# A change to a kernel

A Trainium2 kernel in raw Bass. Each change is traced through the code before it is run; then its result is given, and at the end why.

## The kernel

This version passes the check below. Parts that the changes do not touch are left out, as marked.

~~~python
from contextlib import ExitStack, contextmanager
import concourse.bass as bass
from concourse import mybir
F32 = mybir.dt.float32
I32 = mybir.dt.int32
BF16 = mybir.dt.bfloat16
ALU = mybir.AluOpType
ACT = mybir.ActivationFunctionType
AX = mybir.AxisListType.X
N = 3125
T = 25
P = N // T
D = 256
K2 = D // 128
# ... lines 15 to 22 left out
EPS = 1e-5
# ... lines 24 to 38 left out
def wide(a, p, k, n):
    return a.rearrange("p (a n) -> p a n", a=1).broadcast_to([p, k, n])
# ... lines 41 to 46 left out
    _, values = nc.values_load_multi_w_load_instructions(
        kmap[0:1, bass.ds(at, n)], engines=(engine,), min_val=0, max_val=keys - 1,
        skip_runtime_bounds_check_because="counting_sort makes keys of 0..keys-1")
# ... lines 50 to 62 left out
    for engine in (g.block.sync, g.block.scalar, g.block.tensor, g.block.vector):
        engine(leave)
def bufs(nc, ctx, tag):
    def sb(name, shape, dt=F32):
        return ctx.enter_context(nc.sbuf_tensor(f"{tag}_{name}", shape, dt))
    def ps(name, shape, dt=F32):
        return ctx.enter_context(nc.psum_tensor(f"{tag}_{name}", shape, dt))
    def sem(name):
        return ctx.enter_context(nc.semaphore(f"{tag}_{name}"))
    return sb, ps, sem
def constants(nc, g):
    with ExitStack() as ctx:
        sb, ps, sem = bufs(nc, ctx, "const")
        filled, shaped = sem("filled"), sem("shaped")
        block = ctx.enter_context(stage(nc, g))
# ... lines 78 to 94 left out
        def _(dve):
            nc.vector.memset(g.ones[:, :], 1.0)
            nc.vector.memset(g.zeros[:, :], 0.0)
            nc.vector.memset(g.XN[96:128, :, :], 0.0)
def clear_semaphores(nc, g, wait=None):
# ... lines 100 to 102 left out
        def _(sp):
            if wait is not None:
                wait(sp)
            for first in (s for s in free if s - 1 not in free):
                last = next(s for s in range(first, free[-1] + 1) if s + 1 not in free)
                sp.sem_clear(range(first, last + 1))
    cleared = 4 * g.phase
    @g.block.gpsimd
    def _(pool):
        pool.wait_ge(g.phase_done, cleared)
class Norm:
    DVE_TILES = T // 2 + 1
    def __init__(self, nc, sb, sem, src, dst):
        self.nc, self.src, self.dst = nc, src, dst
        self.st = sb("st", [128, T, 6])
        self.mean, self.spread, self.var, self.std, self.rstd, self.shift = (
            sb(n, [128, T]) for n in ("mean", "spread", "var", "std", "rstd", "shift"))
        self.var_ready, self.std_ready, self.shift_ready, self.by_dve, self.by_act = (
            sem(n) for n in ("var_ready", "std_ready", "shift_ready", "by_dve", "by_act"))
    def start_dve(self, dve, taken=False):
        nc, st, mean, spread, var = self.nc, self.st, self.mean, self.spread, self.var
# ... lines 124 to 159 left out
        sb, ps, sem = bufs(nc, ctx, tag)
        norm = Norm(nc, sb, sem, src, dst)
        block = ctx.enter_context(stage(nc, g))
        @block.vector
        def _(dve):
            norm.start_dve(dve)
            for t in range(norm.DVE_TILES):
                norm.tile_dve(t)
        @block.scalar
        def _(act):
            norm.start_act(act)
            for t in range(norm.DVE_TILES, T):
                norm.tile_act(t)
def linear(nc, g, tag, src, width, w_dram, bias_dram, nout, finish, prepare=None, turn=None, table=None,
# ... lines 174 to 176 left out
    SKEW, BANKS, PLACES = 2, 3, 4
    with ExitStack() as ctx:
        sb, ps, sem = bufs(nc, ctx, tag)
        in_sbuf = w_dram.shape[0] == 128 and len(w_dram.shape) == 3
        w = w_dram if in_sbuf else sb("w", [128, nk, nout])
        bias = sb("bias", [128, nout]) if bias_dram is not None else None
        function, scale_dram, shift_dram = turn or (ACT.Copy, None, None)
        columns = sb("columns", [128, 2, nk]) if turn else None
        xT = sb("xT", [128, PLACES, nk, P])
# ... lines 186 to 188 left out
        turned, turn_read, multiplied, put_away = (sem(m) for m in ("turned", "turn_read", "multiplied", "put_away"))
        stored = sem("stored")
        norm = Norm(nc, sb, sem, norm_of, src) if norm_of is not None else None
        block = ctx.enter_context(stage(nc, g))
# ... lines 193 to 277 left out
        sb, ps, sem = bufs(nc, ctx, tag)
# ... lines 279 to 283 left out
        block = ctx.enter_context(stage(nc, g))
# ... lines 285 to 325 left out
        def _(pool):
            if beside is not None:
                pool.wait_ge(hot_made, 1)
                beside(pool)
        @block.tensor
        def _(pe):
            pe.wait_ge(counted, 1)
            nc.tensor.matmul(pE[0:p, 0:keys], g.tri[0:p, 0:p], total[0:p], start=True, stop=True)
            nc.tensor.matmul(pC[0:p, 0:keys], g.ones[0:p, 0:p], total[0:p], start=True,
                             stop=True).then_inc(summed, 1)
# ... lines 336 to 356 left out
    def _(pool):
        for w in range(NW):
            add_window(nc, g, pool, w, e)
        pool.wait_ge(g.counts_added, 16 * (EC + 1))
# ... lines 361 to 372 left out
    sb, ps, sem = bufs(nc, ctx, "edges")
# ... lines 374 to 380 left out
    cleared, loaded, blank, striped, x_loaded = (sem(m) for m in ("cleared", "loaded", "blank", "striped", "x_loaded"))
    ids_ready, ids_turned, digits_made, digits_stored = (
        sem(m) for m in ("ids_ready", "ids_turned", "digits_made", "digits_stored"))
# ... lines 384 to 387 left out
        psb, pps, _ = bufs(nc, passing, "cells")
# ... lines 389 to 428 left out
            def _(act):
                act.wait_ge(striped, 1)
                act.wait_ge(loaded, 96)
                for j in range(T):
                    if j == FIRST_FILLS:
                        act.wait_ge(digits_stored, 16 * DIGITS)
                    act.dma_start(g.count_cells[j * 128:(j + 1) * 128, :],
                                  e.stripe[:, MIDDLE - j * P:MIDDLE - j * P + N]).then_inc(g.counts_filled, 16)
            @block.tensor
            def _(pe):
                pe.wait_ge(ids_ready, 1)
                for c in range(ET // NT):
                    last = nc.tensor.transpose(pturn[0:NT, c, :], g.cell_id[:, c * NT:(c + 1) * NT], g.ident[:, :])
                last.then_inc(ids_turned, 1)
# ... lines 443 to 524 left out
        sb, ps, sem = bufs(nc, ctx, "same")
# ... lines 526 to 529 left out
        self.weight = sb("weight", [128, WT])
        self.later, self.ident, self.nothing = (sb(m, [128, 128], BF16) for m in ("later", "ident", "nothing"))
        self.scores = ps("scores", [128, self.SCORES, WT * 128])
        self.totals = ps("totals", [128, 2, 512])
        self.loaded = [sem(f"loaded{j}") for j in range(self.RING)]
# ... lines 535 to 570 left out
        last = nc.tensor.matmul(self.scores[:, k % self.SCORES, n:n + 128], self.ident[:, :], self.later[:, :],
                                start=False, stop=True)
# ... lines 573 to 615 left out
        sb, ps, sem = bufs(nc, ctx, "deg")
# ... lines 617 to 624 left out
            def _(sp):
                same.load(sp)
# ... lines 627 to 654 left out
            def _(act):
                for k in range(ET):
                    same.compare(act, k)
# ... lines 658 to 694 left out
            def _(act):
                act.wait_ge(d1, 1)
                nc.scalar.activation(g.dinv1[0:P], g.dinv1[0:P], ACT.Sqrt).then_inc(d2, 1)
                nc.scalar.activation(g.dinv2[0:P], g.dinv2[0:P], ACT.Sqrt).then_inc(d2, 1)
# ... lines 699 to 708 left out
    def _(pool):
        for t in range(first * WT, min(last * WT, EC + 1)):
            add_weight(nc, g, pool, t)
        if last == NW:
            pool.wait_ge(g.weights_added, 16 * (EC + 1))
# ... lines 714 to 716 left out
        sb, ps, sem = bufs(nc, ctx, tag)
# ... lines 718 to 723 left out
        before = [g.count(j, 16 * (ST // R)) - 16 * (ST // R) for j in range(R)]
        block = ctx.enter_context(stage(nc, g))
        @block.sync
        def _(sp):
            for load in loads:
                load(sp)
        @block.scalar
        def _(act):
            nc.scalar.copy(idx[:, :], g.slots[:, 0:ST, field]).then_inc(staged, 1)
# ... lines 733 to 776 left out
def store(nc, g, tag, dram, src, width, done=None, value=16):
    with ExitStack() as ctx:
        stored = done or ctx.enter_context(nc.semaphore(f"{tag}_stored"))
        block = ctx.enter_context(stage(nc, g))
        @block.sync
        def _(sp):
            sp.dma_start(dram.rearrange("(p t) d -> p t d", p=P), src[0:P, :, 0:width]).then_inc(stored, 16)
            sp.wait_ge(stored, value)
def layer0_gnn(nc, g, a, e, XS):
    with ExitStack() as ctx:
        sb, ps, sem = bufs(nc, ctx, "l0g")
# ... lines 788 to 795 left out
            def _(sp):
                sp.dma_start(w[:, :, 0:D], a["L0_gnn_weight"].rearrange("(k p) n -> p k n", p=128)).then_inc(w_loaded, 16)
                sp.dma_start(att[:, 0, :], a["L0_gnn_attn_l"].rearrange("h d -> (h d)").partition_broadcast(128)).then_inc(w_loaded, 16)
                sp.dma_start(att[:, 1, :], a["L0_gnn_attn_r"].rearrange("h d -> (h d)").partition_broadcast(128)).then_inc(w_loaded, 16)
            @block.vector
            def _(dve):
                dve.wait_ge(w_loaded, 48)
                for k, out in ((0, wl[:, :, :]), (1, w[:, :, D:D + 4])):
                    nc.vector.tensor_tensor(turned_att[:, :, :], w[:, :, 0:D], wide(att[:, k, :], 128, K2, D), ALU.mult)
                    dve.drain()
                    nc.vector.tensor_reduce(out, turned_att[:, :, :].rearrange("p k (h d) -> p k h d", h=4), AX, ALU.add)
                    dve.drain()
                dve.wait_ge(e.gathered, e.all_gathered)
        def put(dve, i, product, bias):
            return nc.vector.tensor_copy(row(XT, i), product)
# ... lines 811 to 848 left out
            def _(act):
                act.wait_ge(centred, 1)
                nc.scalar.activation(AL[0:P], AL[0:P], ACT.Exp).then_inc(powers, 1)
# ... lines 852 to 855 left out
        sb, ps, sem = bufs(nc, ctx, "f0")
# ... lines 857 to 867 left out
            loaded, spread, made = sem1("loaded"), sem1("spread"), sem1("made")
            block = sub.enter_context(stage(nc, g))
            @block.sync
            def _(sp):
                sp.dma_start(wxT[:, :, :], a["L0_ffn_W_x"].rearrange("(h c) d -> c h d", c=64)).then_inc(loaded, 16)
                sp.dma_start(wsl[:, :], a["L0_ffn_W_slice"]).then_inc(loaded, 16)
                with nc.allow_non_contiguous_dma("a few hundred values"):
                    sp.dma_start(bx[:, :], a["L0_ffn_b_x"].rearrange("(h c) -> c h", c=64)).then_inc(loaded, 16)
                sp.dma_start(bsl[:, :], a["L0_ffn_b_slice"].partition_broadcast(128)).then_inc(loaded, 16)
                sp.dma_start(temp[:, :], a["L0_ffn_temperature"].rearrange("a h b c -> (a h b c)").partition_broadcast(128)).then_inc(loaded, 16)
                sp.wait_ge(loaded, 80)
# ... lines 879 to 907 left out
        def put(dve, i, product, bias):
            return nc.vector.tensor_tensor(row(SW, i), product, bxs[0:P, :], ALU.add)
# ... lines 910 to 934 left out
            def _(act):
                for c in range(T // G):
                    sw, _ = group(c)
                    act.wait_ge(centred, c + 1)
                    nc.scalar.activation(sw, sw, ACT.Exp).then_inc(powers, 1)
# ... lines 940 to 949 left out
                def _(act):
                    for t in range(T):
                        if t >= G:
                            act.wait_ge(used, t - G + 1)
                        nc.scalar.copy(xs[0:P, t % G, :], SW[0:P, t, :]).then_inc(staged, 1)
# ... lines 955 to 986 left out
        sb, ps, sem = bufs(nc, ctx, "sa")
# ... lines 988 to 997 left out
        loaded, pe_done, dve_done, act_done, moved = (sem(m) for m in ("loaded", "pe_done", "dve_done", "act_done", "moved"))
        block = ctx.enter_context(stage(nc, g))
# ... lines 1000 to 1044 left out
        def _(act):
            act.wait_ge(dve_done, 5)
            nc.scalar.activation(att[:, :, :], att[:, :, :], ACT.Exp, scale=64 ** -0.5).then_inc(act_done, 1)
# ... lines 1048 to 1094 left out
def layer1_gnn(nc, g, a, sort):
# ... lines 1096 to 1099 left out
    with ExitStack() as ctx:
        sb, ps, sem = bufs(nc, ctx, "g1")
# ... lines 1102 to 1109 left out
        loaded = [sem(f"loaded{j}") for j in range(BLOCKS)]
        sort.rooms(ctx)
        w_loaded, summed, acc_read, u_ready, turned, turn_read = (
            sem(m) for m in ("w_loaded", "summed", "acc_read", "u_ready", "turned", "turn_read"))
        made, made_read, third_ready, fourth_ready = (sem(m) for m in ("made", "made_read", "third_ready", "fourth_ready"))
        block = ctx.enter_context(stage(nc, g))
# ... lines 1116 to 1131 left out
        def _(pe):
            def turn(p, j):
                m = TURN[p] + j
                pe.wait_ge(u_ready, m + 1)
                if m >= 2:
                    pe.wait_ge(turn_read, m - 1)
                nc.tensor.transpose(psT[0:WIDTH[p], m % 2, 0:P], u[0:P, m % 2, 0:WIDTH[p]], g.ident[0:P, 0:P]).then_inc(turned, 1)
            def multiply(p, j):
                m = TURN[p] + j
                out, w, rows = {0: (64, w2, 128), 2: (128, w3, 64), 3: (D, w4, 128)}[p]
                pe.wait_ge(turn_read, m + 1)
                if m >= 2:
                    pe.wait_ge(made_read, m - 1)
                nc.tensor.matmul(psL[0:P, m % 2, 0:out], uT[0:rows, m % 2, :], w[0:rows, :], start=True, stop=True).then_inc(made, 1)
# ... lines 1146 to 1229 left out
class EdgeSort:
    TOTALS, OFFSETS, RANKS, ROWS = 2, 9, 12, 39
    def __init__(self, nc, g, ctx):
        sb, ps, sem = bufs(nc, ctx, "sort")
        self.nc, self.g = nc, g
        self.rec, self.row = sb("rec", [128, ET, 4]), sb("row", [128, ET], I32)
        self.cleared, self.loaded, self.blank, self.filled, self.counted, self.summed, self.placed = (
            sem(m) for m in ("cleared", "loaded", "blank", "filled", "counted", "summed", "placed"))
        self.scattered = g.scattered
    def rooms(self, sub):
        sb, ps, _ = bufs(self.nc, sub, "sort")
# ... lines 1241 to 1248 left out
    def load(self, sp, a):
        g, loaded = self.g, self.loaded
        sp.wait_ge(self.cleared, 3)
        load_edges(self.nc, g, "sort", sp, self.raw, (a["src"], a["dst"], a["edge_type_8"]), loaded)
        weight = a["edge_weight"]
# ... lines 1254 to 1356 left out
    def scatter(self, multiplied):
# ... lines 1358 to 1360 left out
        def _(pool):
            pool.wait_ge(self.filled, 16)
            pool.wait_ge(self.placed, 1)
            pool.wait_ge(g.phase_done, linear_done)
            for c in range(ET):
                if c and c % AT_ONCE == 0:
                    pool.wait_ge(self.scattered, 16 * c)
                    pool.wait_ge(multiplied, c // AT_ONCE)
# ... lines 1369 to 1375 stand in the diff
        H6, H7 = sb("H6", [128, T, D]), sb("H7", [128, T, D])
        H = (H6, H7)
        linear(nc, g, "g2l6", H6, D, a["L2_gnn_W6"], None, D, scaled(nc, H6, g.dinv2), norm_of=g.XN,
               turn=(ACT.Identity, a["L2_gnn_ln6_g"], a["L2_gnn_ln6_b"]))
# ... lines 1380 to 1382 left out
        w7, wp = sb("w7", [128, K2, D]), sb("wp", [128, K2, D])
        b6, b7, bp = sb("b6", [128, D]), sb("b7", [128, D]), sb("bp", [128, D])
        columns = sb("columns", [128, 2, K2])
# ... lines 1386 to 1391 stand in the diff
        made, made_read, var_ready, std_ready = (sem(m) for m in ("made", "made_read", "var_ready", "std_ready"))
        block = ctx.enter_context(stage(nc, g))
        @block.sync
        def _(sp):
            for out, name in ((w7, "W7"), (wp, "Wp")):
                sp.dma_start(out[:, :, :], a["L2_gnn_" + name].rearrange("(k p) n -> p k n", p=128)).then_inc(w_loaded, 16)
            for out, name in ((b6, "b6"), (b7, "b7"), (bp, "bp")):
                sp.dma_start(out[:, :], a["L2_gnn_" + name].partition_broadcast(128)).then_inc(w_loaded, 16)
            with nc.allow_non_contiguous_dma("a few hundred values"):
                for k, name in enumerate(("ln7_g", "ln7_b")):
                    sp.dma_start(columns[:, k, :], a["L2_gnn_" + name].rearrange("(k p) -> p k", p=128)).then_inc(w_loaded, 16)
            for i in range(2 * T):
                if i >= BLOCKS:
# ... lines 1405 to 1410 stand in the diff
        @block.tensor
        def _(pe):
            def turn(p, j):
                m = p * T + j
                pe.wait_ge(u_ready, m + 1)
                if m >= 2:
                    pe.wait_ge(turn_read, m - 1)
                for k in range(K2):
                    last = nc.tensor.transpose(psT[:, m % 2, k * P:(k + 1) * P], u[0:P, m % 2, k * 128:(k + 1) * 128], g.ident[0:P, 0:P])
                last.then_inc(turned, 1)
            def multiply(p, j):
                m = p * T + j
                pe.wait_ge(turn_read, m + 1)
# ... lines 1424 to 1428 left out
                last.then_inc(made, 1)
            pe.wait_ge(w_loaded, 16 * 7)
# ... lines 1431 to 1455 stand in the diff
                    if 1 <= j <= T:
                        m = p * T + j - 1
                        act.wait_ge(turned, m + 1)
                        if m >= 2:
                            act.wait_ge(made, m - 1)
                        for k in range(K2):
                            if p == 0:
                                last = nc.scalar.activation(uT[:, m % 2, k, :], psT[:, m % 2, k * P:(k + 1) * P], ACT.Identity,
                                                            bias=columns[:, 1, k:k + 1], scale=columns[:, 0, k:k + 1])
                            else:
                                last = nc.scalar.copy(uT[:, m % 2, k, :], psT[:, m % 2, k * P:(k + 1) * P])
                        last.then_inc(turn_read, 1)
                    if p == 0 and j >= 2:
                        m = j - 2
# ... lines 1470 to 1480 stand in the diff
                        dve.wait_ge(summed, i + 1)
                        nc.vector.scalar_tensor_tensor(out=tmp[0:P, :], in0=acc[0:P, i % 3, 0:D], scalar=g.dinv2[0:P, j:j + 1],
                                                       in1=(b6, b7)[p][0:P, :], op0=ALU.mult, op1=ALU.add).then_inc(acc_read, 1)
                        dve.drain()
                        if i >= 2:
                            dve.wait_ge(turned, i - 1)
                        nc.vector.scalar_tensor_tensor(out=x if p == 0 else to, in0=tmp[0:P, :], scalar=0.0, in1=x,
                                                       op0=ALU.max, op1=ALU.add)
                        if p == 0:
                            dve.drain()
                            nc.vector.bn_stats(st[0:P, :], x)
                            dve.drain()
                            nc.vector.bn_aggr(mv[0:P, :], st[0:P, :])
                            dve.drain()
                            nc.vector.tensor_scalar(ve[0:P, :], mv[0:P, 1:2], EPS, None, ALU.add).then_inc(var_ready, 1)
                            dve.wait_ge(std_ready, j + 1)
                            nc.vector.reciprocal(rstd[0:P, :], std[0:P, :])
# ... lines 1498 to 1510 stand in the diff
    NC = NR * D // 512
    with ExitStack() as ctx:
        sb, ps, sem = bufs(nc, ctx, "g3")
        w = sb("w", [128, K2, NR, D])
        bias = sb("bias", [128, D])
        xs, xT, ys = sb("xs", [128, G, D]), sb("xT", [128, G, K2, P]), sb("ys", [128, G, NR * D])
        psT, psO = ps("psT", [128, 3, 512]), ps("psO", [128, NC, 512])
        w_loaded, b_loaded, staged, turned, turn_read = (sem(m) for m in ("w_loaded", "b_loaded", "staged", "turned", "turn_read"))
        multiplied, put_away, turn = sem("multiplied"), sem("put_away"), sem("turn")
        stored = [sem(f"stored{j}") for j in range(G)]
        relations = g.relations.rearrange("(p t r) d -> t p (r d)", r=NR, p=P)
        block = ctx.enter_context(stage(nc, g))
        @block.sync
        def _(sp):
            for k in range(K2):
                sp.dma_start(w[:, k, :, :], a["L3_gnn_weight"][:, k * 128:(k + 1) * 128, :].rearrange("r p n -> p r n")).then_inc(w_loaded, 16)
            sp.dma_start(bias[:, :], a["L3_gnn_bias"].partition_broadcast(128)).then_inc(b_loaded, 16)
            sp.wait_ge(sort.scattered, 16 * ET)
            sp.dma_start(g.slots[:, 0:ST, :], g.slots_dram[0:128 * ST, :].rearrange(
                "(p t) f -> p t f", p=128)).then_inc(g.slots_back, 16)
            with sp.Fori(0, T // G) as i:
                for j in range(G):
                    sp.wait_ge(put_away, (i * G + j + 2) * NC)
# ... lines 1534 to 1540 left out
        def _(pe):
            pe.wait_ge(w_loaded, 16 * K2)
            with pe.Fori(0, T // G) as i:
                for j in range(G):
                    pe.wait_ge(staged, i * G + j + 1)
                    pe.wait_ge(turn_read, i * G + j + 1)
# ... lines 1547 to 1549 left out
                    last.then_inc(turned, 1)
                for j in range(G):
                    pe.wait_ge(turn_read, i * G + j + 3)
# ... lines 1553 to 1583 left out
def route(nc, g, tag, logits, n, first, softmax_first=False, hot=None, weight=None):
    with ExitStack() as ctx:
        sb, ps, sem = bufs(nc, ctx, tag)
# ... lines 1587 to 1590 left out
        block = ctx.enter_context(stage(nc, g))
# ... lines 1592 to 1594 left out
        def _(dve):
            if softmax_first:
                nc.vector.tensor_reduce(top[0:P, 0], L, AX, ALU.max)
                dve.drain()
                nc.vector.tensor_tensor(L, L, deep(top[0:P, 0], P, T, n), ALU.subtract).then_inc(centred, 1)
# ... lines 1600 to 1620 left out
            nc.vector.tensor_tensor(weight[0:P, :, 1], top[0:P, 1], top[0:P, 0], ALU.subtract).then_inc(centred, 1)
# ... lines 1622 to 1628 left out
        def _(act):
            if softmax_first:
                act.wait_ge(centred, 1)
                nc.scalar.activation(L, L, ACT.Exp).then_inc(powers, 1)
            act.wait_ge(centred, 2 if softmax_first else 1)
            nc.scalar.activation(weight[0:P, :, 1], weight[0:P, :, 1], ACT.Exp).then_inc(powers, 1)
def gate(nc, g, tag, w, b, n, out, more_loads=()):
# ... lines 1636 to 1641 stand in the diff
    SLOTS = (2 * N + NE * 127) // 128
    AHEAD, CUT = 4, 5
    assert SLOTS % AHEAD == 0
    with ExitStack() as ctx:
        sb, ps, sem = bufs(nc, ctx, "f1")
        logits, chosen, weight = sb("logits", [128, T, NE]), sb("chosen", [128, T, 2]), sb("weight", [128, T, 2])
# ... lines 1648 to 1662 left out
        def _(sp):
            for out, name in ((beta, "beta"), (gamma, "gamma")):
                sp.dma_start(out[:, :], a["L1_ffn_" + name].partition_broadcast(128)).then_inc(affine_loaded, 16)
            for lo, hi in STRIPS:
                sp.dma_start(g.table256.rearrange("(p t) d -> p t d", p=P)[lo:hi], g.XN[lo:hi]).then_inc(kept, 16)
        route(nc, g, "f1r", logits, NE, chosen, weight=weight)
        with ExitStack() as sub:
            sb1, ps1, sem1 = bufs(nc, sub, "f1s")
            hot, tiles = sb1("hot", [128, NE, 2 * T]), sb1("tiles", [1, SLOTS + AHEAD])
            first, value = sb1("first", [128, 1]), sb1("value", [128, 2 * T])
            def values(dve):
# ... lines 1674 to 1727 left out
            def _(sp):
                sp.wait_ge(kept, 32)
        with ExitStack() as sub:
            sb1, ps1, sem1 = bufs(nc, sub, "f1e")
# ... lines 1732 to 1735 left out
            xT, hT = sb1("xT", [128, 2, D]), sb1("hT", [128, 2, F])
# ... lines 1737 to 1739 left out
            loads, stores = 16 * (SLOTS // AHEAD + 1), 16 * (SLOTS // AHEAD)
# ... lines 1741 to 1856 left out
        with ExitStack() as sub:
            sb1, ps1, sem1 = bufs(nc, sub, "f1y")
# ... lines 1859 to 1862 left out
            norm = Norm(nc, sb1, sem1, g.XN, g.XN)
            with stage(nc, g) as block:
                @block.sync
                def _(sp):
                    for c in range(C):
                        for lo, hi in STRIPS:
                            sp.dma_start(Y[lo:hi, c * G:(c + 1) * G], moe[lo:hi, c * G:(c + 1) * G]).then_inc(back[c], 16)
                @block.vector
                def _(dve):
# ... lines 1872 to 1883 left out
                    for c in range(C):
                        tiles = slice(c * G, (c + 1) * G)
                        dve.wait_ge(norm.by_act, (c + 1) * G)
                        nc.vector.tensor_tensor(g.XN[0:P, tiles], g.XN[0:P, tiles], wide(gamma[0:P, :], P, G, D), ALU.mult)
                        dve.drain()
                        nc.vector.tensor_tensor(g.X[0:P, tiles], g.X[0:P, tiles], g.XN[0:P, tiles], ALU.add)
                @block.scalar
                def _(act):
# ... lines 1892 to 1928 stand in the diff
            def _(dve):
                nc.vector.tensor_tensor(hot[0:P], hot[0:P], weight[0:P].rearrange("p t (k a) -> p t k a", a=1)
                                        .broadcast_to([P, T, 2, NE]), ALU.mult)
                dve.drain()
                nc.vector.tensor_tensor(coef[0:P], hot[0:P, :, 0, :], hot[0:P, :, 1, :], ALU.add)
        GROUPS_ = ((0, 3), (3, 2))
        WIDE = 3 * P
        xs, xT = sb("xs", [128, G, D]), sb("xT", [128, K2, G * P])
        hs, he = sb("hs", [128, 2, WIDE]), sb("he", [128, NE, WIDE])
        h2s, h2e = sb("h2s", [128, WIDE]), sb("h2e", [H2 + 1, NE, WIDE])
        acc = sb("acc", [128, D])
        pT, pR, pO = ps("pT", [128, 2, 512]), ps("pR", [128, 3, 512]), ps("pO", [128, 3, 512])
        set1, staged, turned, turn_read = (sem(m) for m in ("set1", "staged", "turned", "turn_read"))
        made, put_away, outs, outs_read = (sem(m) for m in ("made", "put_away", "outs", "outs_read"))
        NH = 2 + NE + 1 + NE
# ... lines 1944 to 1950 stand in the diff
                    pe.wait_ge(staged, i * G + j + 1)
                    pe.wait_ge(turn_read, i * G + j + (1 if j else 2))
                    for k in range(K2):
                        last = nc.tensor.transpose(pT[:, j % 2, k * P:(k + 1) * P], xs[0:P, j, k * 128:(k + 1) * 128], g.ident[0:P, 0:P])
                    last.then_inc(turned, 1)
                pe.wait_ge(turn_read, (i + 1) * G + 2)
                for m, (t0, nt) in enumerate(GROUPS_):
# ... lines 1958 to 1962 left out
                    for q, pairs in enumerate(pieces):
                        at = m * NH + q
                        rows = H2 if q > 2 + NE else 128
                        pe.wait_ge(put_away, i * (2 * NH) + at + (1 if at else 2))
                        for k, (lhs, rhs) in enumerate(pairs):
                            last = nc.tensor.matmul(pR[0:rows, at % 3, 0:w], lhs, rhs, start=(k == 0), stop=(k == len(pairs) - 1))
                        last.then_inc(made, 1)
                    pe.wait_ge(put_away, i * (2 * NH) + (m + 1) * NH + 2)
                    for t in range(nt):
                        n = i * G + t0 + t
                        rows = slice(t * P, (t + 1) * P)
                        parts = [(h2s[:, rows], s3[:, :])] + [(h2e[:, e, rows], e3[:, e, :]) for e in range(NE)]
                        for q, (lhs, rhs) in enumerate(parts):
                            if q % 2 == 0:
                                pe.wait_ge(outs_read, n * 3 + q // 2 + 1)
                            last = nc.tensor.matmul(pO[0:P, q // 2, (q % 2) * D:(q % 2 + 1) * D], lhs, rhs, start=True, stop=True)
                            if q % 2 or q == NE:
# ... lines 1980 to 1986 stand in the diff
            with act.Fori(0, T // G) as i:
                for j in range(G):
                    act.wait_ge(turned, i * G + j + 1)
                    nc.scalar.copy(xs[0:P, j, :], row(g.XN, i * G + j)).then_inc(staged, 1)
                for j in range(G):
                    act.wait_ge(turned, i * G + j + 1 + G)
                    nc.scalar.copy(xT[:, :, j * P:(j + 1) * P], pT[:, j % 2, 0:K2 * P].rearrange("p (k r) -> p k r", k=K2)).then_inc(turn_read, 1)
                for m, (t0, nt) in enumerate(GROUPS_):
# ... lines 1995 to 1997 left out
                    places += [(h2s[:, 0:w], sb2_[:, :])]
                    places += [(h2e[0:H2, e, 0:w], eb2[:, e:e + 1]) for e in range(NE)]
                    for q, (place, bias) in enumerate(places):
                        at = m * NH + q
                        rows = H2 if q > 2 + NE else 128
                        act.wait_ge(made, i * (2 * NH) + at + 1)
                        nc.scalar.activation(place, pR[0:rows, at % 3, 0:w], ACT.Relu, bias=bias).then_inc(put_away, 1)
        @block.vector
# ... lines 2006 to 2013 stand in the diff
                    for q in range(NE + 1):
                        dve.drain()
# ... lines 2016 to 2018 left out
                        if q == 0:
                            last = nc.vector.tensor_tensor(acc[0:P, :], part, row(g.X, n), ALU.add)
# ... lines 2021 to 2026 left out
def layer3_ffn(nc, g, a):
    NE, _, F = a["L3_ffn_w1"].shape
    KF = F // 128
    C = -(-(5 * N) // (4 * NE))
    CS = 4
    with ExitStack() as ctx:
        sb, ps, sem = bufs(nc, ctx, "f3")
        logits = sb("logits", [128, T, NE])
# ... lines 2035 to 2038 left out
        b_loaded, loaded = sem("b_loaded"), [sem(f"loaded{j}") for j in range(2)]
        def load_expert(sp, ex, j):
            sp.dma_start(w1[:, j, :, :], a["L3_ffn_w1"][ex].rearrange("a (k p) n -> p (a k) n", p=128)).then_inc(loaded[j], 16)
            sp.dma_start(w2[:, j, :, :], a["L3_ffn_w2"][ex].rearrange("a (k p) n -> p (a k) n", p=128)).then_inc(loaded[j], 16)
            sp.dma_start(b2[:, j, :], a["L3_ffn_b2"][ex, :].rearrange("a n -> (a n)").partition_broadcast(128)).then_inc(loaded[j], 16)
# ... lines 2044 to 2063 left out
        def _(sp):
            for lo, hi in STRIPS:
                sp.dma_start(rows[lo:hi, :, 0:D], g.XN[lo:hi]).then_inc(kept_norms, 16)
# ... lines 2067 to 2086 left out
            def _(act):
                act.wait_ge(centred, 1)
                nc.scalar.activation(L, L, ACT.Exp).then_inc(powers, 1)
        TILES = NE * CS
        to, node, odds = sb("to", [128, TILES], I32), sb("node", [128, TILES], I32), sb("odds", [128, TILES])
        with ExitStack() as sub:
            sb1, ps1, sem1 = bufs(nc, sub, "f3s")
# ... lines 2094 to 2106 left out
            def _(sp):
                sp.wait_ge(kept_rows, 16 * 5)
                sp.wait_ge(kept_norms, 32)
# ... lines 2110 to 2161 left out
        with ExitStack() as sub:
            sb1, ps1, sem1 = bufs(nc, sub, "f3e")
            xs, xT = sb1("xs", [128, 2, CS, 2 * D]), sb1("xT", [128, K2, CS * 128])
# ... lines 2165 to 2174 left out
            def _(sp):
                for e in range(NE - 2):
                    sp.wait_ge(used, e + 1)
                    load_expert(sp, bass.ds(e + 2, 1), e % 2)
                for j in range(2):
                    sp.wait_ge(stored[j], y_there[NE - 2 + j])
# ... lines 2181 to 2271 left out
def build(nc, a, out):
    with ExitStack() as ctx:
        def sb(name, shape, dt=F32):
            return ctx.enter_context(nc.sbuf_tensor(name, shape, dt))
        def dram(name, shape, dt=F32):
            return nc.dram_tensor(name, shape, dt, kind="Internal").ap()
        g = Shared()
        g.X = sb("X", [128, T, D])
        g.XN = sb("XN", [128, T, D])
        g.ident = sb("ident", [128, 128])
# ... lines 2282 to 2289 left out
        asb, _, _ = bufs(nc, ctx, "added")
        g.cell_row, g.cell_weight = asb("row", [128, ET], I32), asb("weight", [128, ET])
        cells = ExitStack()
        csb, _, _ = bufs(nc, cells, "cells")
# ... lines 2294 to 2308 left out
        g.block, g.phase = None, 0
# ... lines 2310 to 2316 left out
        g.block = ctx.enter_context(nc.Block())
# ... lines 2318 to 2327 left out
        with ExitStack() as sorted_edges:
            g.slots = sorted_edges.enter_context(nc.sbuf_tensor("slots", [128, ST + R // 2, 4], F32))
            with ExitStack() as keep:
                sort = EdgeSort(nc, g, keep)
                layer1_gnn(nc, g, a, sort)
                with ExitStack() as early:
                    NE, _, F = a["L1_ffn_w1"].shape
# ... lines 2335 to 2342 stand in the diff
TURNED = ("L0_ffn_W_x", "L2_gnn_W6", "L2_gnn_W7", "L2_gnn_Wp", "L3_gnn_weight")
def kernel(**inputs):
    import numpy as np
# ... lines 2346 to 2358 left out
~~~

## The check

Each version is built for the chip and then run in the instruction-level simulator with its race detector on. The run must end, and the outputs must be finite and agree with the reference within bounds. A version can fail by a data race, a semaphore race, a deadlock, NaN or inf, wrong values, a read of memory that it has not written, or a refusal by the build. The simulator fills memory that was never written with NaN and refuses most reads of bytes that still belong to an earlier tile. The race detector takes semaphore waits and drains, with what follows from them, as order. Queue order serves between TensorE's matmuls and transposes, except in the row-tile case below; on another engine it does not order a compute instruction's write after an earlier compute instruction's read, whatever the distance. It also counts as data races, when nothing orders them, two engines on one PSUM bank and 32-partition quadrant, reads included; two matmuls from different row tiles of one tiling mode into one bank and quadrant; and two Pool instructions in which different Q7 cores both read or both write the same 16 partitions, the cores being counted from each operand's start partition. A wait on an engine's compute instruction covers its earlier compute instructions. Most reads of SBUF or PSUM bytes last written under another tensor's name are refused, padding included.

## Change 1, to the kernel above

~~~diff
--- before.py
+++ after.py
@@ -1369,7 +1369,7 @@
                 pool.indirect_dma_start(out=g.slots_dram[:, :],
                                         out_offset=bass.IndirectOffsetOnAxis(ap=self.row[:, c:c + 1], axis=0),
                                         in_=self.rec[:, c, :], in_offset=None).then_inc(self.scattered, 16)
-def layer2_gnn(nc, g, a, sort):
+def layer2_gnn(nc, g, a, sort, gating, loads):
     layer_norm(nc, g, "g2n", g.X, g.XN)
     with ExitStack() as ctx:
         sb, ps, sem = bufs(nc, ctx, "g2")
@@ -1386,6 +1386,7 @@
         tmp, tmp2 = sb("tmp", [128, D]), sb("tmp2", [128, D])
         st, mv, ve, std, rstd = sb("st", [128, 6]), sb("mv", [128, 2]), sb("ve", [128, 1]), sb("std", [128, 1]), sb("rstd", [128, 1])
         acc, psT, psL = ps("acc", [128, 3, 512]), ps("psT", [128, 2, 512]), ps("psL", [128, 2, 512])
+        gating.bank = ps("gate", [128, 512])
         loaded = [sem(f"loaded{j}") for j in range(BLOCKS)]
         w_loaded, summed, acc_read, u_ready, turned, turn_read = (
             sem(m) for m in ("w_loaded", "summed", "acc_read", "u_ready", "turned", "turn_read"))
@@ -1405,6 +1406,9 @@
                     sp.wait_ge(summed, i - BLOCKS + 1)
                 if i == 0:
                     sp.wait_ge(g.weights_added, 16 * (EC + 1))
+                if i == T:
+                    gating.load(sp)
+                    loads.load(sp)
                 j = i % T
                 sp.dma_start(blocks[:, i % BLOCKS, :], g.weight_cells[j * 128:(j + 1) * 128, :]).then_inc(loaded[i % BLOCKS], 16)
         sort.scatter(summed)
@@ -1431,25 +1435,33 @@
             for p in range(2):
                 if p == 1:
                     pe.wait_ge(made_read, T)
-                for j in range(T + 2):
+                for j in range(T + 2 + p):
                     if j < T:
                         i = p * T + j
                         pe.wait_ge(loaded[i % BLOCKS], 16 * (i // BLOCKS + 1))
                         if i >= 3:
                             pe.wait_ge(acc_read, i - 2)
                         for t in range(T):
+                            if p == 1 and t == T // 2 and j >= 3:
+                                gating.turn(pe, j - 3)
                             last = nc.tensor.matmul(acc[0:P, i % 3, 0:D], blocks[0:P, i % BLOCKS, t * P:(t + 1) * P],
                                                     H[p][0:P, t, :], start=(t == 0), stop=(t == T - 1))
                         last.then_inc(summed, 1)
                     if 1 <= j <= T:
                         turn(p, j - 1)
-                    if 2 <= j:
+                    if 2 <= j < T + 2:
                         multiply(p, j - 2)
+                    if p == 1 and j >= 3:
+                        if j >= T:
+                            gating.turn(pe, j - 3)
+                        gating.multiply(pe, j - 3)
         @block.scalar
         def _(act):
             act.wait_ge(w_loaded, 16 * 7)
             for p in range(2):
-                for j in range(T + 2):
+                for j in range(T + 2 + p):
+                    if p == 1 and j >= 3:
+                        gating.copy(act, j - 3)
                     if p == 0 and j < T:
                         act.wait_ge(var_ready, j + 1)
                         nc.scalar.activation(std[0:P], ve[0:P], ACT.Sqrt).then_inc(std_ready, 1)
@@ -1470,11 +1482,13 @@
                         act.wait_ge(made, m + 1)
                         nc.scalar.activation(H7[0:P, m, :], psL[0:P, m % 2, 0:D], ACT.Copy,
                                              scale=g.dinv2[0:P, m:m + 1]).then_inc(made_read, 1)
+                    if p == 1 and 2 <= j < T + 2:
+                        gating.root(act, j - 2)
         @block.vector
         def _(dve):
             dve.wait_ge(w_loaded, 16 * 7)
             for p in range(2):
-                for j in range(T + 2):
+                for j in range(T + 2 + p):
                     if j < T:
                         i = p * T + j
                         x, to = g.XN[0:P, j, :], u[0:P, i % 2, :]
@@ -1498,13 +1512,19 @@
                             dve.drain()
                             nc.vector.tensor_scalar(to, x, mv[0:P, 0:1], rstd[0:P, :], ALU.subtract, ALU.mult)
                         dve.drain().then_inc(u_ready, 1)
-                    if p == 1 and j >= 2:
+                    if p == 1 and 2 <= j < T + 2:
                         m = T + j - 2
                         dve.wait_ge(made, m + 1)
                         nc.vector.tensor_tensor(tmp2[0:P, :], psL[0:P, m % 2, 0:D], bp[0:P, :], ALU.add).then_inc(made_read, 1)
                         dve.drain()
                         nc.vector.tensor_tensor(g.X[0:P, j - 2, :], tmp2[0:P, :], g.X[0:P, j - 2, :], ALU.add)
                         dve.drain()
+                        gating.norm(dve, j - 2)
+                        if j == 2:
+                            dve.wait_ge(loads.loaded, 208)
+                        nc.vector.tensor_tensor(g.X[0:P, j - 2, :], g.X[0:P, j - 2, :], loads.sb3[0:P, :], ALU.add)
+                    if p == 1 and j >= 3:
+                        gating.put(dve, j - 3)
 def layer3_table(nc, g, a, sort):
     layer_norm(nc, g, "g3n", g.X, g.XN)
     NR = a["L3_gnn_weight"].shape[0]
@@ -1636,6 +1656,61 @@
     def put(dve, i, product, bias):
         return nc.vector.tensor_tensor(row(out, i), product, bias[0:P, :], ALU.add)
     linear(nc, g, tag, g.XN, D, w, b, n, put, norm_of=g.X, more_loads=more_loads)
+class TileGate:
+    def __init__(self, nc, g, ctx, tag, w_dram, b_dram, n):
+        sb, ps, sem = bufs(nc, ctx, tag)
+        self.nc, self.g, self.n, self.w_dram, self.b_dram = nc, g, n, w_dram, b_dram
+        self.logits = sb("logits", [128, T, n])
+        self.w, self.bias, self.xT = sb("w", [128, K2, n]), sb("bias", [128, n]), sb("xT", [128, K2, P])
+        self.st, self.mv, self.ve, self.std, self.rstd = (
+            sb(m, [128, k]) for m, k in (("st", 6), ("mv", 2), ("ve", 1), ("std", 1), ("rstd", 1)))
+        self.loaded, self.var_ready, self.std_ready, self.normed, self.turned, self.turn_read, self.made, self.put_away = (
+            sem(m) for m in ("loaded", "var_ready", "std_ready", "normed", "turned", "turn_read", "made", "put_away"))
+    def load(self, sp):
+        sp.dma_start(self.w[:, :, :], self.w_dram.rearrange("(k p) n -> p k n", p=128)).then_inc(self.loaded, 16)
+        sp.dma_start(self.bias[:, :], self.b_dram.partition_broadcast(128)).then_inc(self.loaded, 16)
+    def norm(self, dve, t):
+        nc, x = self.nc, self.g.X[0:P, t, :]
+        nc.vector.bn_stats(self.st[0:P, :], x)
+        dve.drain()
+        nc.vector.bn_aggr(self.mv[0:P, :], self.st[0:P, :])
+        dve.drain()
+        nc.vector.tensor_scalar(self.ve[0:P, :], self.mv[0:P, 1:2], EPS, None, ALU.add).then_inc(self.var_ready, 1)
+        dve.wait_ge(self.std_ready, t + 1)
+        nc.vector.reciprocal(self.rstd[0:P, :], self.std[0:P, :])
+        dve.drain()
+        nc.vector.tensor_scalar(self.g.XN[0:P, t, :], x, self.mv[0:P, 0:1], self.rstd[0:P, :],
+                                ALU.subtract, ALU.mult).then_inc(self.normed, 1)
+    def root(self, act, t):
+        act.wait_ge(self.var_ready, t + 1)
+        self.nc.scalar.activation(self.std[0:P], self.ve[0:P], ACT.Sqrt).then_inc(self.std_ready, 1)
+    def turn(self, pe, t):
+        nc, g = self.nc, self.g
+        pe.wait_ge(self.normed, t + 1)
+        if t:
+            pe.wait_ge(self.put_away, t)
+        for k in range(K2):
+            last = nc.tensor.transpose(self.bank[:, k * P:(k + 1) * P], g.XN[0:P, t, k * 128:(k + 1) * 128], g.ident[0:P, 0:P])
+        last.then_inc(self.turned, 1)
+    def copy(self, act, t):
+        act.wait_ge(self.turned, t + 1)
+        if t:
+            act.wait_ge(self.made, t)
+        self.nc.scalar.copy(self.xT[:, :, :], self.bank[:, 0:K2 * P].rearrange("p (k r) -> p k r", k=K2)).then_inc(self.turn_read, 1)
+    def multiply(self, pe, t):
+        pe.wait_ge(self.turn_read, t + 1)
+        if t == 0:
+            pe.wait_ge(self.loaded, 32)
+        for k in range(K2):
+            last = self.nc.tensor.matmul(self.bank[0:P, 256:256 + self.n], self.xT[:, k, :], self.w[:, k, :],
+                                         start=(k == 0), stop=(k == K2 - 1))
+        last.then_inc(self.made, 1)
+    def put(self, dve, t):
+        if t == 0:
+            dve.wait_ge(self.loaded, 32)
+        dve.wait_ge(self.made, t + 1)
+        self.nc.vector.tensor_tensor(self.logits[0:P, t, :], self.bank[0:P, 256:256 + self.n], self.bias[0:P, :],
+                                     ALU.add).then_inc(self.put_away, 1)
 def layer1_ffn(nc, g, a):
     NE, _, F = a["L1_ffn_w1"].shape
     KF = F // 128
@@ -1892,37 +1967,44 @@
                     norm.start_act(act)
                     for t in range(T):
                         norm.tile_act(t)
-def layer2_ffn(nc, g, a):
+class SharedExperts:
+    def __init__(self, nc, g, a, ctx):
+        NE, _, H1 = a["L2_ffn_eW1"].shape
+        H2 = a["L2_ffn_eW2"].shape[2]
+        sb, ps, sem = bufs(nc, ctx, "f2")
+        self.nc, self.a = nc, a
+        self.s1, self.s2, self.s3 = sb("s1", [128, K2, 256]), sb("s2", [128, 2, 128]), sb("s3", [128, D])
+        self.e1, self.e2, self.e3 = sb("e1", [128, K2, NE, H1]), sb("e2", [128, NE, H2]), sb("e3", [H2 + 1, NE, D])
+        self.sb1, self.sb2, self.sb3 = sb("sb1", [128, 2]), sb("sb2", [128, 1]), sb("sb3", [128, D])
+        self.eb1, self.eb2 = sb("eb1", [128, NE]), sb("eb2", [H2, NE])
+        self.H2 = H2
+        self.loaded = sem("loaded")
+    def load(self, sp):
+        nc, a, H2, loaded = self.nc, self.a, self.H2, self.loaded
+        for out, src in ((self.s1[:, :, :], a["L2_ffn_sW1"].rearrange("(k p) n -> p k n", p=128)),
+                         (self.s2[:, :, :], a["L2_ffn_sW2"].rearrange("(k p) n -> p k n", p=128)),
+                         (self.s3[:, :], a["L2_ffn_sW3"]),
+                         (self.e1[:, 0], a["L2_ffn_eW1"][:, 0:128, :].rearrange("e p n -> p e n")),
+                         (self.e1[:, 1], a["L2_ffn_eW1"][:, 128:256, :].rearrange("e p n -> p e n")),
+                         (self.e2[:, :, :], a["L2_ffn_eW2"].rearrange("e p n -> p e n")),
+                         (self.e3[0:H2], a["L2_ffn_eW3"].rearrange("e p n -> p e n")),
+                         (self.e3[H2:H2 + 1, :, :], a["L2_ffn_eb3"].rearrange("(a e) n -> a e n", a=1)),
+                         (self.sb3[:, :], a["L2_ffn_sb3"].partition_broadcast(128))):
+            sp.dma_start(out, src).then_inc(loaded, 16)
+        with nc.allow_non_contiguous_dma("a few hundred values"):
+            sp.dma_start(self.sb1[:, :], a["L2_ffn_sb1"].rearrange("(k p) -> p k", p=128)).then_inc(loaded, 16)
+            sp.dma_start(self.sb2[:, :], a["L2_ffn_sb2"].rearrange("(p k) -> p k", k=1)).then_inc(loaded, 16)
+            sp.dma_start(self.eb1[:, :], a["L2_ffn_eb1"].rearrange("e p -> p e")).then_inc(loaded, 16)
+            sp.dma_start(self.eb2[:, :], a["L2_ffn_eb2"].rearrange("e p -> p e")).then_inc(loaded, 16)
+def layer2_ffn(nc, g, a, gating, loads):
     NE, _, H1 = a["L2_ffn_eW1"].shape
     H2 = a["L2_ffn_eW2"].shape[2]
     with ExitStack() as ctx:
-        sb, ps, sem = bufs(nc, ctx, "f2")
-        logits, chosen, weight = sb("logits", [128, T, NE]), sb("chosen", [128, T, 2]), sb("weight", [128, T, 2])
+        sb, ps, sem = bufs(nc, ctx, "f2m")
+        chosen, weight = sb("chosen", [128, T, 2]), sb("weight", [128, T, 2])
         hot, coef = sb("hot", [128, T, 2, NE]), sb("coef", [128, T, NE])
-        s1, s2, s3 = sb("s1", [128, K2, 256]), sb("s2", [128, 2, 128]), sb("s3", [128, D])
-        e1, e2, e3 = sb("e1", [128, K2, NE, H1]), sb("e2", [128, NE, H2]), sb("e3", [H2 + 1, NE, D])
-        sb1_, sb2_, sb3_ = sb("sb1", [128, 2]), sb("sb2", [128, 1]), sb("sb3", [128, D])
-        eb1, eb2 = sb("eb1", [128, NE]), sb("eb2", [H2, NE])
-        loaded = sem("loaded")
-        with stage(nc, g) as block:
-            @block.sync
-            def _(sp):
-                for out, src in ((s1[:, :, :], a["L2_ffn_sW1"].rearrange("(k p) n -> p k n", p=128)),
-                                 (s2[:, :, :], a["L2_ffn_sW2"].rearrange("(k p) n -> p k n", p=128)),
-                                 (s3[:, :], a["L2_ffn_sW3"]),
-                                 (e1[:, 0], a["L2_ffn_eW1"][:, 0:128, :].rearrange("e p n -> p e n")),
-                                 (e1[:, 1], a["L2_ffn_eW1"][:, 128:256, :].rearrange("e p n -> p e n")),
-                                 (e2[:, :, :], a["L2_ffn_eW2"].rearrange("e p n -> p e n")),
-                                 (e3[0:H2], a["L2_ffn_eW3"].rearrange("e p n -> p e n")),
-                                 (e3[H2:H2 + 1, :, :], a["L2_ffn_eb3"].rearrange("(a e) n -> a e n", a=1)),
-                                 (sb3_[:, :], a["L2_ffn_sb3"].partition_broadcast(128))):
-                    sp.dma_start(out, src).then_inc(loaded, 16)
-                with nc.allow_non_contiguous_dma("a few hundred values"):
-                    sp.dma_start(sb1_[:, :], a["L2_ffn_sb1"].rearrange("(k p) -> p k", p=128)).then_inc(loaded, 16)
-                    sp.dma_start(sb2_[:, :], a["L2_ffn_sb2"].rearrange("(p k) -> p k", k=1)).then_inc(loaded, 16)
-                    sp.dma_start(eb1[:, :], a["L2_ffn_eb1"].rearrange("e p -> p e")).then_inc(loaded, 16)
-                    sp.dma_start(eb2[:, :], a["L2_ffn_eb2"].rearrange("e p -> p e")).then_inc(loaded, 16)
-        gate(nc, g, "f2g", a["L2_ffn_gW"], a["L2_ffn_gb"], NE, logits)
+        s1, s2, s3, e1, e2, e3 = loads.s1, loads.s2, loads.s3, loads.e1, loads.e2, loads.e3
+        sb1_, sb2_, eb1, eb2, logits = loads.sb1, loads.sb2, loads.eb1, loads.eb2, gating.logits
         route(nc, g, "f2r", logits, NE, chosen, softmax_first=True, hot=hot, weight=weight)
         with stage(nc, g) as block:
             @block.vector
@@ -1944,7 +2026,6 @@
         block = ctx.enter_context(stage(nc, g))
         @block.tensor
         def _(pe):
-            pe.wait_ge(loaded, 208)
             pe.wait_ge(set1, 1)
             with pe.Fori(0, T // G) as i:
                 for j in range(G):
@@ -1980,7 +2061,6 @@
                                 last.then_inc(outs, 1)
         @block.scalar
         def _(act):
-            act.wait_ge(loaded, 208)
             act.sem_inc(turned, G)
             act.sem_inc(turn_read, 2)
             act.sem_inc(put_away, 2)
@@ -2006,8 +2086,6 @@
         def _(dve):
             nc.vector.memset(h2e[H2:H2 + 1, :, :], 1.0).then_inc(set1, 1)
             dve.sem_inc(outs_read, 3)
-            dve.wait_ge(loaded, 208)
-            nc.vector.tensor_tensor(g.X[0:P], g.X[0:P], wide(sb3_[0:P, :], P, T, D), ALU.add)
             with dve.Fori(0, T // G) as i:
                 for j in range(G):
                     n = i * G + j
@@ -2335,8 +2413,11 @@
                     g.w2 = early.enter_context(nc.sbuf_tensor("w2", [128, NE * F // 128 * D], F32))
                     layer1_ffn(nc, g, a)
                 clear_semaphores(nc, g)
-                layer2_gnn(nc, g, a, sort)
-                layer2_ffn(nc, g, a)
+                with ExitStack() as held:
+                    loads = SharedExperts(nc, g, a, held)
+                    gating = TileGate(nc, g, held, "f2g", a["L2_ffn_gW"], a["L2_ffn_gb"], a["L2_ffn_eW1"].shape[0])
+                    layer2_gnn(nc, g, a, sort, gating, loads)
+                    layer2_ffn(nc, g, a, gating, loads)
                 layer3_table(nc, g, a, sort)
             clear_semaphores(nc, g)
             layer3_ffn(nc, g, a)
~~~

### Trace

1. Diff, in order.
   - `layer2_gnn` takes `gating` and `loads`. One PSUM bank `gate` [128, 512] is added beside `acc` (3 banks), `psT` (2) and `psL` (2).
   - SP: at `i == T`, `gating.load` and `loads.load` are issued.
   - PE: the pass loop runs to `T + 2 + p`. `gating.turn` is put inside the accumulation of `acc`; `gating.multiply` comes at the end of a trip.
   - ACT: `gating.copy` opens a trip and `gating.root` ends it.
   - DVE: `gating.norm`, an add of `loads.sb3` into `g.X`, and `gating.put`.
   - `TileGate`: SBUF `logits, w, bias, xT, st, mv, ve, std, rstd`; eight semaphores.
   - `SharedExperts`: the former loads of `layer2_ffn`, with semaphore `loaded`. `layer2_ffn` loses its load stage, its `gate` call, three `loaded, 208` waits and the whole-tensor `sb3_` add. `build` holds both objects over both layers.

2. PSUM space and bank use. 3 + 2 + 2 + 1 = 8 banks, exactly the eight of a partition. Bank `gate` holds transposes in columns 0 to 249 and products from 256. Tile t: PE transposes, then `turned`; ACT copies after `turned >= t+1`; PE multiplies after `turn_read >= t+1`; DVE reads after `made >= t+1`; PE turns t+1 after `put_away >= t+1`. At t = 0, 1 and 24 each handover waits on the preceding user, so no two engines meet in the bank.

3. Does a transpose in the middle of an open accumulation spoil it? The Trainium skill's PSUM page says that the bits are cleared in the bank written, per quadrant. `acc[.., i % 3]` lies in other banks than `gate`, so the partial sum stands. The product at 256 uses `start=(k == 0)` after the transpose, and the transposed columns have already been copied. Closed.

4. Deadlock, second pass (p = 1).
   - j = 2: PE sums tile 27, turns (1, 1), multiplies (1, 0). DVE reads `made >= 26`, does `norm(0)`, and waits `std_ready >= 1`; ACT gives that from `root(0)` in the same trip, after its `uT` copy for m = 26, which needs `turned >= 27` from PE's trip 2. That transpose needs `u_ready >= 27`, raised in DVE's trip 1. No cycle.
   - j = 3: PE at t = 12 waits `normed >= 1`, from DVE's trip 2. ACT's `copy(0)` waits `turned >= 1`, then PE's `multiply(0)` waits `turn_read >= 1`; DVE's `put(0)` follows `made >= 1`.
   - j = 14: `turn(11)` waits `put_away >= 11`, which is `put(10)` in DVE's trip 13, fed by PE's `multiply(10)` in trip 13. Closed.
   - j = 27: only `turn(24)`, `copy(24)`, `multiply(24)`, `put(24)` run; `normed >= 25` came from trip 26. At j = 25 and 26 the branch `if j >= T` supplies turns 22 and 23. Turns 0 to 21 come from j = 3 to 24. All 25 are present once.

5. SP loads. At `i == 25` SP waits for `summed`, then issues 2 and 13 DMAs: counts 32 and 9 + 4 = 13, times 16 = 208. These match `wait_ge(self.loaded, 32)` and `wait_ge(loads.loaded, 208)`. Each is a full total on its own semaphore, so partial DMA counts cannot satisfy it. PE and DVE each wait 32 at t = 0. The removed 208 waits in `layer2_ffn` are covered at least on DVE by the wait at j == 2; the ordering of later stages on other engines lies in `stage`, whose lines are left out.

6. `TileGate` scratch on DVE and ACT. `ve` for t+1 is written after DVE waited `std_ready >= t+1`, so ACT's read of t is over. `std` for t+1 is written by ACT after `var_ready >= t+2`, whose DVE instruction follows `reciprocal` of t. `st` and `mv` for t+1 are rewritten after several drains of the next trip (the drain before `u_ready`, the one after `tmp2`). `xT` of t is rewritten after `made >= t`. Nothing open here.

7. `g.XN`. `norm(j-2)` writes `g.XN[0:P, j-2, :]`. Its last second-pass reader on DVE is the `scalar_tensor_tensor` with `in1=x` at trip j-2, followed by drains. PE reads XN after `normed`, which is raised on the writing instruction. Ordered.

8. `g.X` on DVE, with neighbours. At trip j the order is:
   - `tensor_tensor(g.X[0:P, j - 2, :], tmp2, g.X...)`, then `dve.drain()`: the write is finished.
   - `bn_stats(self.st, x)` with `x = self.g.X[0:P, t, :]`; drain, so this read is finished.
   - `bn_aggr`, drain, `tensor_scalar` to `ve`, wait, `reciprocal`, `dve.drain()`.
   - `tensor_scalar(self.g.XN[0:P, t, :], x, ...)` with `.then_inc(self.normed, 1)`: a second read of `g.X` tile t.
   - at j == 2 only, `dve.wait_ge(loads.loaded, 208)`.
   - `tensor_tensor(g.X[0:P, j - 2, :], g.X[0:P, j - 2, :], loads.sb3..., ALU.add)`: a write of the same bytes.
   Question: what orders the last read before that write? No `dve.drain()` lies between them. `normed` is waited on only by PE, in `gating.turn`, and DVE waits nothing that follows from it before the add. The wait at j == 2 is met by SP's DMAs, issued after `summed >= 25 - BLOCKS + 1`, which knows nothing of this read.

9. Could queue order on DVE carry it? The check says that queue order outside TensorE does not order a write after an earlier read, at any distance. The Trainium skill's VectorE page describes the pipeline flush as a start-to-start gap and not as a visibility fence. At j = 3 through 26 not even a wait stands between the two instructions. The pair is the same tile, partitions 0 to 124, 256 columns, 25 times. The later drain in the next trip comes after the write. This stays open.

10. Remaining places, briefly. The sb3 add reads `loads.sb3` after 208. `put(j-3)` writes `logits` tile j-3 once. New operands are legal: ACT and DVE read PSUM, DVE has a single PSUM input, PE writes only PSUM. The size of the `held` tensors depends on H1 and H2, which are not printed, so no SBUF total can be formed.

11. Forecast. Banks, semaphore counts and the trip pipeline hold together, and the run does not appear to hang. The undrained read of `g.X` tile t by the normalising `tensor_scalar`, followed directly by the in-place bias add, is unordered on every schedule. The values would probably come out right, so the race report is the first failure expected.

Verdict before the run: it fails with a data race (chance of passing: 8 in 100).

### Result

The version passed the check. It also gave the right result on a Trainium2 chip.

## Why change 1 passed

A near version failed with a data race:

~~~text
PsumBankConflict: PSUM bank conflict (core 0): DVE READ(g2_gate) and the earlier Activation READ(g2_gate) both use PSUM bank 7, partitions 0-31, and nothing orders them: the earlier instruction is Activation instruction #1304 and engine DVE is only synchronized with Activation instructions through #1303.
Prior Instruction I-24031 : ACT TensorCopy wait:S[f2g_made]>=1 out=[dt.float32@f2g_xT_set:[[250, 128], [1, 250]]] in=[dt.float32@g2_gate_set:[[512, 128], [1, 250]]]  update:S[f2g_turn_read]++1
[cut]
~~~

From that version to this one (the hunks that bear on the fault; 6 others are left out):

~~~diff
--- before.py
+++ after.py
@@ -1687,5 +1689,5 @@
         pe.wait_ge(self.normed, t + 1)
         if t:
-            pe.wait_ge(self.turn_read, t)
+            pe.wait_ge(self.put_away, t)
         for k in range(K2):
             last = nc.tensor.transpose(self.bank[:, k * P:(k + 1) * P], g.XN[0:P, t, k * 128:(k + 1) * 128], g.ident[0:P, 0:P])
@@ -1698,7 +1700,5 @@
     def multiply(self, pe, t):
         pe.wait_ge(self.turn_read, t + 1)
-        if t:
-            pe.wait_ge(self.put_away, t)
-        else:
+        if t == 0:
             pe.wait_ge(self.loaded, 32)
         for k in range(K2):
~~~

The riskiest place is the single `gate` bank, which PE, ACT and DVE take in turn. In this version `turn` does `pe.wait_ge(self.put_away, t)`. DVE's `put(t-1)` must therefore finish before PE transposes tile t, and `copy(t)` follows through `turned >= t+1`. Within a tile, `turn_read` and `made` carry the bank from ACT to PE to DVE.

In the near version `turn` waited only for `turn_read >= t`, and `put_away` stood in `multiply`. Transpose 1 could then run while `put(0)` was still due. ACT #1304 waits `f2g_made >= 1`, which is `copy(1)`. The DVE read is most likely `put(0)`, because `put(1)` follows `copy(1)` through `made >= 2`. Both only read, in columns 256 onward and 0 to 249, but in one bank and quadrant. The deciding rule, given by the check and by the Trainium skill's PSUM page, is that two engines on one bank and quadrant conflict, reads included. The page measured this as a hardware error.

The wait does not block the schedule: `put(t-1)` comes one DVE trip before `turn(t)` needs it, and the turn sits inside the 25-matmul sum while t ≤ 21.

The trace in hindsight. Step 2 closed the decisive bank handover correctly. The forecast in step 11 went wrong: it took the `tensor_scalar` read of `g.X`, followed by the `loads.sb3` add, as a race that the check would report. The facts in steps 8 and 9 hold: no drain or relevant wait is printed between the two, and the stated queue-order rule seems to cover them. The detector nevertheless did not report the pair, and no printed line or message says why.

In this version DVE's program puts the adds for j = 2 and 3 before its `put(0)`. Whether the near version had the same pair is not shown, since six of its hunks are left out, so its bank conflict says nothing about the pair.

For the chip, the VectorE page cited in step 9 says the next operation does not start until the pipe empties, though it adds that one not held starts earlier. Its measured hazard is read-after-write, whereas this pair is a write after a read. Step 9 carried the visibility warning over to a different case.

To carry over. When several engines share one PSUM bank, follow each reuse from the last reader of the previous tile, on whichever engine, to the first access of the next, since a wait on one reader leaves the other open unless the reader waited on itself follows the other through waits. Keep a measured read-after-write warning apart from a write after a read.
